# A change to a kernel

A Trainium2 kernel in Tile for eight cores. Each change is traced through the code before it is run; then its result is given, and at the end why.

## The inputs

From the reference program:

~~~python
kernel_name = 'mk_recurrent_d1_jaxref_r8_d59457'
~~~

The reference program's inputs, by name, type and shape, before any split over the cores:

~~~text
L0_attn_x: bfloat16 [4, 1024, 256]
L0_attn_l_q1: bfloat16 [8]
L0_attn_l_k1: bfloat16 [8]
L0_attn_l_q2: bfloat16 [8]
L0_attn_l_k2: bfloat16 [8]
L0_attn_wq: bfloat16 [512, 256]
L0_attn_wk: bfloat16 [512, 256]
L0_attn_wv: bfloat16 [256, 256]
L0_attn_wo: bfloat16 [256, 256]
L0_ffn_router_weight: bfloat16 [8, 256]
L0_ffn_router_bias: bfloat16 [8]
L0_ffn_gate_up_proj: bfloat16 [8, 256, 512]
L0_ffn_gate_up_proj_bias: bfloat16 [8, 512]
L0_ffn_down_proj: bfloat16 [8, 256, 256]
L0_ffn_down_proj_bias: bfloat16 [8, 256]
~~~

## The kernel

This version passes the check below. Lines that stand in the diff are not repeated here, as marked.

~~~python
import math
from contextlib import ExitStack
import ml_dtypes
import numpy as np
import concourse.bass as bass
import concourse.tile as tile
from concourse import mybir
from concourse.kernels.custom_comms.mesh import tile_mesh_allgather_device
BF = mybir.dt.bfloat16
F16 = mybir.dt.float16
F32 = mybir.dt.float32
I32 = mybir.dt.int32
ALU = mybir.AluOpType
AF = mybir.ActivationFunctionType
AX = mybir.AxisListType
L_INIT = 0.8 - 0.6 * math.exp(-0.3)
SCALE = 1.0 / math.sqrt(32.0)
T7 = math.tanh(0.851 * 7.0)
RSQRT_MAGIC = 0x5F3759DF
Y_LO, Y_HI = 1e-29, 1e32
def input_shard_spec():
    return {"L0_attn_x": (("core_a", "core_b"), None, None)}
def _consts():
    ident = np.eye(128, dtype=np.float32)
    tris, nats, natf = [], [], []
    for par in (0, 1):
        kg = np.arange(128)
        qg = 2 * np.arange(64) + par
        vis = kg[:, None] <= qg[None, :]
        tris.append(np.concatenate([vis, vis], 1).astype(np.float32))
        nats.append(np.concatenate([np.where(vis.T, 0.0, -1e30)] * 2, 0).astype(np.float32))
        vf = np.arange(256)[None, :] <= (2 * np.arange(128) + par)[:, None]
        natf.append(np.where(vf, 0.0, -1e30).astype(np.float32))
    return ident, np.stack(tris), np.stack(nats), np.stack(natf)
def _rsqrt(nc, pool, y, v, shape, tag, iters):
    a = pool.tile(shape, F32, name=f"{tag}_a", tag=f"{tag}_a")
    nc.vector.tensor_scalar(y.bitcast(I32), v.bitcast(I32), -0.5, float(RSQRT_MAGIC), ALU.mult, ALU.add)
    for _ in range(iters):
        nc.vector.scalar_tensor_tensor(a[:], y, -0.5, y, ALU.mult, ALU.mult)
        nc.vector.tensor_tensor(a[:], a[:], v, ALU.mult)
        nc.vector.scalar_tensor_tensor(y, a[:], 1.5, y, ALU.add, ALU.mult)
def kernel(tc, ins, outs):
    nc = tc.nc
    V, A, G, PE, SP = nc.vector, nc.scalar, nc.gpsimd, nc.tensor, nc.sync
    ident_np, tri_np, nat_np, natf_np = _consts()
    bf = ml_dtypes.bfloat16
    c_ident = nc.inline_tensor(ident_np.astype(bf), name="c_ident")
    c_tri = nc.inline_tensor(tri_np.astype(bf), name="c_tri")
    c_nat = nc.inline_tensor(nat_np.astype(bf), name="c_nat")
    c_natf = nc.inline_tensor(natf_np.astype(bf), name="c_natf")
    x_in = ins["L0_attn_x"]
    out = outs[0]
    with ExitStack() as es:
        cp = es.enter_context(tc.tile_pool(name="cp", bufs=1))
        wk = es.enter_context(tc.tile_pool(name="wk", bufs=2))
        ps_sc = es.enter_context(tc.tile_pool(name="ps_sc", bufs=2, space=bass.MemoryType.PSUM))
        ps_1 = es.enter_context(tc.tile_pool(name="ps_1", bufs=1, space=bass.MemoryType.PSUM))
        dp = es.enter_context(tc.tile_pool(name="dp", bufs=1, space=bass.MemoryType.DRAM))
        def sc_tile():
            return ps_sc.tile([128, 2, 512], F32, name="sc", tag="sc")
        junk = cp.tile([128, 512], BF, name="junk")
        V.memset(junk[:], 0.0)
        jk = cp.tile([128, 1], F32, name="jk")
        V.memset(jk[:], 1.0)
        eps = cp.tile([128, 1], F32, name="eps")
        V.memset(eps[:], 1e-5)
        A.activation(jk[:], jk[:], AF.Sqrt)
        def warm(n):
# ... lines 69 to 75 stand in the diff
            SP.dma_start(xs[:, 2 * i:2 * i + 2], xv[:, 2 * i:2 * i + 2])
        ident = cp.tile([128, 128], BF, name="ident")
        A.dma_start(ident[:], c_ident[:, :])
        wq_n = cp.tile([128, 4, 256], BF, name="wq_n")
        wk_n = cp.tile([128, 4, 256], BF, name="wk_n")
        wv_n = cp.tile([128, 2, 256], BF, name="wv_n")
        wo_n = cp.tile([128, 2, 256], BF, name="wo_n")
        A.dma_start(wq_n[:], ins["L0_attn_wq"].rearrange("(t p) d -> p t d", p=128))
        A.dma_start(wk_n[:], ins["L0_attn_wk"].rearrange("(t p) d -> p t d", p=128))
        A.dma_start(wv_n[:], ins["L0_attn_wv"].rearrange("(t p) d -> p t d", p=128))
        par = SP.partition_id() & 1
        parv = V.partition_id() & 1
        nat = cp.tile([128, 128], BF, name="nat")
        tri = cp.tile([128, 128], BF, name="tri")
        SP.dma_start(nat[:], c_nat[bass.ds(par, 1)].rearrange("o p c -> (o p) c"))
        SP.dma_start(tri[:], c_tri[bass.ds(par, 1)].rearrange("o p c -> (o p) c"))
        rw_n = cp.tile([8, 256], BF, name="rw_n")
        SP.dma_start(rw_n[:], ins["L0_ffn_router_weight"][:, :])
        rb = cp.tile([8, 1], BF, name="rb")
        SP.dma_start(rb[:], ins["L0_ffn_router_bias"][:].unsqueeze(1))
        gu_in, dn_in = ins["L0_ffn_gate_up_proj"], ins["L0_ffn_down_proj"]
        gw = cp.tile([128, 8, 2, 512], BF, name="gw", tag="big")
        gb = cp.tile([128, 8, 512], BF, name="gb")
        dw = cp.tile([128, 8, 2, 256], BF, name="dw")
        gwm = cp.tile([128, 8, 2, 512], F16, name="gwm")
        gub = cp.tile([8, 512], BF, name="gub")
        gu16 = cp.tile([8, 512], F16, name="gu16")
        SP.dma_start(gub[:], ins["L0_ffn_gate_up_proj_bias"][:, :])
        gud = dp.tile([8, 512], F16, name="gud")
        G.tensor_copy(gu16[:, 0:512:2], gub[:, 0:512:2])
        G.tensor_scalar(gu16[:, 1:512:2], gub[:, 1:512:2], 1.0, None, ALU.add)
        SP.dma_start(gud[:], gu16[:])
        for e0 in (0, 2, 4, 6):
            es_ = slice(e0, e0 + 2)
            SP.dma_start(gb[:, es_], gu_in[e0:e0 + 2, 127, :].unsqueeze(0).to_broadcast([128, 2, 512]))
            SP.dma_start(gw[:, es_], gu_in[e0:e0 + 2].rearrange("e (h p) c -> p e h c", p=128))
            if e0 == 0:
                SP.dma_start(gwm[127:128, :, 0, :], gud[:].unsqueeze(0))
            SP.dma_start(dw[:, es_], dn_in[e0:e0 + 2].rearrange("e (h p) c -> p e h c", p=128))
            if e0 == 0:
                dnb = cp.tile([8, 256], BF, name="dnb")
                SP.dma_start(dnb[:], ins["L0_ffn_down_proj_bias"][:, :])
                lv = cp.tile([128, 4, 8], BF, name="lv")
                for i, n in enumerate(["L0_attn_l_q1", "L0_attn_l_k1", "L0_attn_l_q2", "L0_attn_l_k2"]):
                    SP.dma_start(lv[:, i], ins[n][:].partition_broadcast(128))
            if e0 == 2:
                SP.dma_start(wo_n[:], ins["L0_attn_wo"].rearrange("(t p) d -> p t d", p=128))
        xo = cp.tile([128, 4, 256], BF, name="xo")
        SP.dma_start(xo[:], x_in[0].rearrange("(m p two) d -> two p m d", m=4, two=2)[bass.ds(par, 1)].rearrange("o p m d -> (o p) m d"))
        natf = cp.tile([128, 256], BF, name="natf")
        SP.dma_start(natf[:], c_natf[bass.ds(par, 1)].rearrange("o p c -> (o p) c"))
        id16 = cp.tile([128, 128], F16, name="id16")
        G.tensor_copy(id16[:], ident[:])
        P0 = cp.tile([128, 16, 256], BF, name="P0")
        vv = cp.tile([128, 8, 8, 33], F16, name="vv")
        G.memset(vv[:, :, :, 32:33], 1.0)
        onesc = cp.tile([128, 128], F32, name="onesc")
        G.memset(onesc[:], -1.6 * SCALE / (128.0 * 8.0))
# ... lines 134 to 151 stand in the diff
        ve = cp.tile([128, 8], F32, name="ve")
        xn = cp.tile([128, 8, 256], F16, name="xn")
        xnT = cp.tile([128, 2, 8, 128], F16, name="xnT")
        xoT = cp.tile([128, 2, 512], F16, name="xoT")
        xoM = cp.tile([128, 2, 512], F16, name="xoM")
# ... lines 157 to 230 stand in the diff
            pb = psb[:].bitcast(BF).rearrange("p a b -> p (a b)").rearrange("p (g c q) -> p g c q", g=16, c=2)
            for r in range(4):
                for u in range(2):
                    PE.transpose(pb[:, 2 * r + u].rearrange("p c q -> p (c q)"), pn[:, r, u, :], ident[:])
            for c in range(2):
                V.tensor_copy(P0[:, :, 128:192].rearrange("p (u c r) q -> p c r u q", u=2, c=2)[:, c], pb[:, 0:8, c, :].rearrange("p (r u) q -> p r u q", u=2))
        def moe_weights(e, eng):
            for h, n in ((0, 127), (1, 128)):
                eng.tensor_tensor(gwm[0:n, e, h], gw[0:n, e, h], gb[0:n, e], ALU.subtract)
        gate = cp.tile([128, 4, 256], F16, name="gate")
        W = cp.tile([128, 8, 512], F16, name="W")
        wT = cp.tile([8, 512], F16, name="wT")
        dnb2 = cp.tile([8, 256], BF, name="dnb2")
        rwT = cp.tile([128, 2, 8], F16, name="rwT")
        wd = dp.tile([8, 512], F16, name="wd")
        def router_weights():
            rwm = cp.tile([8, 256], F16, name="rwm")
            rwf = cp.tile([8, 1], F32, name="rwf")
            G.tensor_copy(rwf[:], rw_n[:, 127:128])
            G.tensor_scalar(rwm[:], rw_n[:], rwf[:], None, ALU.subtract)
            G.tensor_copy(rwm[:, 127:128], rb[:])
            psr = ps_1.tile([128, 512], F32, name="psU", tag="psU")
            prv = psr[:].bitcast(F16)
            for h in range(2):
# ... lines 255 to 292 stand in the diff
            for dst, off in ((G_, 0), (U_, 1)):
                for m in range(2):
                    cols = bass.ds(256 * m + off, 128, 2)
                    for h in range(2):
                        PE.matmul(dst[:, m, :], gwm[:, e, h, cols], xoM[:, h, 256 * c:256 * c + 256], start=h == 0, stop=h == 1)
            th = wk.tile([128, 2, 256], F16, name="th")
            A.activation(th[:], G_[:], AF.Tanh, scale=0.851)
            V.tensor_scalar(th[:], th[:], T7, 1.0, ALU.min, ALU.add)
            gl = wk.tile([128, 2, 256], F16, name="gl")
            V.scalar_tensor_tensor(gl[:], G_[:], 7.0, th[:], ALU.min, ALU.mult)
            uc = wk.tile([128, 2, 256], F16, name="uc")
            V.tensor_scalar(uc[:], U_[:], 8.0, -6.0, ALU.min, ALU.max)
            uw = wk.tile([128, 2, 256], F16, name="uw")
# ... lines 306 to 314 stand in the diff
            th = wk.tile([128, 2, 256], F32, name="sth")
# ... lines 316 to 328 stand in the diff
            Pr[m] = [cp.tile([128, 2, 256 * (m + 1)], BF, name=f"P{m}_{i}") for i in range(NR)]
            for tl in Pr[m]:
                G.memset(tl[:, :, 0:64], 0.0)
        cnt = {1: 0, 2: 0, 3: 0}
        def pair_scores(m, pr):
            t, r0 = pr // 2, 2 * (pr % 2)
            if m == 0:
                P = P0[:, 2 * pr:2 * pr + 2, :]
            else:
                P = Pr[m][cnt[m] % NR]
                cnt[m] += 1
                P = P[:]
            order = [2 * m + 1, 2 * m] + list(range(2 * m))
            nb = (len(order) + 3) // 4
            for b in range(nb):
                blk = order[4 * b:4 * b + 4]
                ps = sc_tile()
                for i, j in enumerate(blk):
                    for r2 in range(2):
                        r = r0 + r2
                        lo = 64 if (j == 2 * m + 1 or m == 0) else 0
                        PE.matmul(ps[:, r2, 128 * i + lo:128 * i + 128], kT[32 * r:32 * r + 32, t, 128 * j:128 * j + 128],
                                  qT[32 * r:32 * r + 32, t, 128 * m + lo:128 * m + 128], start=True, stop=True, tile_position=(32 * r, 0))
                if m == 0:
                    A.activation(P.rearrange("p r (b x) -> p r b x", b=2)[:, :, :, 64:128], ps[:, :, 0:256].rearrange("p r (b x) -> p r b x", b=2)[:, :, :, 64:128], AF.Exp, bias=cb[:], scale=SCALE)
                    V.tensor_tensor(P[:, :, 64:128], P[:, :, 64:128], tri[:, 0:64].unsqueeze(1).to_broadcast([128, 2, 64]), ALU.mult)
                else:
                    lo = 64 if b == 0 else 0
                    n = 128 * len(blk)
                    A.activation(P[:, :, 512 * b + lo:512 * b + n], ps[:, :, lo:n], AF.Exp, bias=cb[:], scale=SCALE)
                    if b == 0:
                        V.tensor_tensor(P[:, :, 64:192], P[:, :, 64:192], tri[:].unsqueeze(1).to_broadcast([128, 2, 128]), ALU.mult)
            return P, order
        def pair_av(av, P, order, pr):
            for r2 in range(2):
                hv = (2 * pr + r2) % 8
                for i, j in enumerate(order):
                    PE.matmul(av[:, hv, :], P[:, r2, 128 * i:128 * i + 128], vv[:, j, hv, :], start=i == 0, stop=i == len(order) - 1)
# ... lines 367 to 373 stand in the diff
            le = cp.tile([128, 2], F32, name="le")
            V.tensor_tensor(lp[:], lv[:, 0:4:2], lv[:, 1:4:2], ALU.mult)
# ... lines 376 to 388 stand in the diff
                o2 = wk.tile([128, 8, 32], F32, name="o2")
                V.tensor_tensor(o2[:], av[:, :, 0:32], rs[:].unsqueeze(2).to_broadcast([128, 8, 32]), ALU.mult)
                V.tensor_tensor(om[:], om[:], o2[:], ALU.add)
            return om
        def attn_out(m, om):
            sq = wk.tile([128, 64, 4], F32, name="sq")
            omf = om[:].rearrange("p h d -> p (h d)")
            G.tensor_tensor(sq[:].rearrange("p g k -> p (g k)"), omf, omf, ALU.mult)
            ms = wk.tile([128, 64], F32, name="ms")
            V.tensor_reduce(ms[:], sq[:], AX.X, ALU.add)
            V.tensor_scalar(ms[:], ms[:], 0.25, 1e-6, ALU.mult, ALU.add)
            rr = wk.tile([128, 64], F32, name="rr")
            _rsqrt(nc, wk, rr[:], ms[:], [128, 64], "rms", 2)
            on = wk.tile([128, 64, 4], F16, name="on")
            V.tensor_tensor(on[:], omf.rearrange("p (g k) -> p g k", k=4), rr[:].unsqueeze(2).to_broadcast([128, 64, 4]), ALU.mult)
            pst = ps_1.tile([128, 8, 33], F32, name="psA", tag="psA")
            ptv = pst[:].rearrange("p a b -> p (a b)").bitcast(F16)
            onf = on[:].rearrange("p g k -> p (g k)")
            for h in range(2):
                PE.transpose(ptv[:, 128 * h:128 * h + 128], onf[:, 128 * h:128 * h + 128], id16[:])
            oT = wk.tile([128, 2, 128], F16, name="oT")
            V.tensor_copy(oT[:].rearrange("p a b -> p (a b)"), ptv[:, 0:256])
# ... lines 411 to 429 stand in the diff
            for half in range(2):
                av = ps_1.tile([128, 8, 33], F32, name="psA", tag="psA")
                for hv in range(8):
                    g = 8 * half + hv
                    t, r = g // 4, g % 4
                    ps = sc_tile()
                    pf = ps[:].rearrange("p a b -> p (a b)")
                    for j in range(nb):
                        PE.matmul(pf[:, 128 * j:128 * j + 128], qT[32 * r:32 * r + 32, t, 128 * m:128 * m + 128],
                                  kT[32 * r:32 * r + 32, t, 128 * j:128 * j + 128], start=True, stop=True, tile_position=(32 * r, 0))
                    fs = sm[:].rearrange("p a b c -> p (a b c)")
                    if m:
                        V.tensor_copy(fs[:, 0:256 * m], pf[:, 0:256 * m])
                    V.tensor_tensor(fs[:, 256 * m:256 * m + 256], pf[:, 256 * m:256 * m + 256], natf[:], ALU.add)
                    fm = wk.tile([128, 1], F32, name="fm")
                    V.tensor_reduce(fm[:], fs[:, 0:128 * nb], AX.X, ALU.max)
                    V.tensor_scalar(fs[:, 0:128 * nb], fs[:, 0:128 * nb], fm[:], None, ALU.subtract)
                    fp = pn[:].rearrange("p a b c -> p (a b c)")
                    A.activation(fp[:, 0:128 * nb], fs[:, 0:128 * nb], AF.Exp, scale=SCALE)
                    pst = sc_tile()
                    ptb = pst[:].bitcast(BF).rearrange("p a b -> p (a b)")
                    for j in range(nb):
                        PE.transpose(ptb[:, 128 * j:128 * j + 128], fp[:, 128 * j:128 * j + 128], ident[:])
                    ft = Pr[3][0][:, 0, :]
# ... lines 454 to 460 stand in the diff
        ov = out.rearrange("b (m p two) d -> m p b two d", m=4, two=2)
        def finish(ms):
            ms_ = slice(ms[0], ms[-1] + 1)
            for m in ms:
                tmp = wk.tile([128, 256], F16, name="tmp")
                V.tensor_tensor(tmp[:], satt[:, m], gate[:, m], ALU.mult)
                V.tensor_tensor(send[:, m, :], tmp[:], xo[:, m, :], ALU.add)
            with tc.collective(replica_groups=[list(range(8))], shared_outs=[every[:, m] for m in ms], sems=len(ms)) as cc:
                for i, m in enumerate(ms):
                    cc.remote_dma_broadcast_einops(every[:, m], send[:, m], remote_sem=cc.sems[i], repeat="R p f -> S p R f")
                for i, m in enumerate(ms):
                    cc.wait_inc(cc.sems[i], 16, acquire=[every[:, m]])
            for m in ms:
                SP.dma_start(ov[m], every[:, m].rearrange("p (b two) d -> p b two d", two=2))
        def guard(ms):
            n = len(ms)
            ok = wk.tile([128, 16 * n], F32, name="ok")
            okn = wk.tile([128, 1], F32, name="okn")
            flag = wk.tile([1, 1], I32, name="flag")
            Yf = Y[:, ms[0]:ms[-1] + 1].rearrange("p m u h -> p (m u h)")
            V.tensor_scalar(ok[:], Yf, Y_LO, None, ALU.is_ge)
            V.scalar_tensor_tensor(ok[:], Yf, Y_HI, ok[:], ALU.is_le, ALU.mult)
            V.tensor_reduce(okn[:], ok[:], AX.X, ALU.add)
            psf = ps_1.tile([128, 8, 33], F32, name="psA", tag="psA")
            PE.matmul(psf[0:1, 0, 0:1], okn[:], ones[:, 0:1], start=True, stop=True)
            V.tensor_copy(flag[:], psf[0:1, 0, 0:1])
            cnt_ok = nc.values_load(flag[0:1, 0:1], min_val=0, max_val=2048 * n)
            with tc.If(cnt_ok < 2048 * n, preferred_fallthrough_block=False):
                for m in ms:
                    attn_tile_exact(m)
        moe = moe_gen()
        state = {"w": 0.0, "r": 0}
        def advance(w, per, off, top):
            state["w"] += w
# ... lines 495 to 528 stand in the diff
        finish((2, 3))
~~~

## The check

Each version is built for the chip and then run in the instruction-level simulator with its race detector on. The run must end, and the outputs must be finite and agree with the reference within bounds. A version can fail by a data race, a semaphore race, a deadlock, NaN or inf, wrong values, a read of memory that it has not written, or a refusal by the build. The simulator fills memory that was never written with NaN and refuses most reads of bytes that still belong to an earlier tile. Tile gives a tile its slot at its first write; tiles of one tag take their slots in the order in which the code first writes them, while other ready work may be reordered; a deadlock over slots is found when the kernel is built.

## Change 1, to the kernel above

~~~diff
--- before.py
+++ after.py
@@ -69,7 +69,6 @@
             ps = ps_1.tile([128, 512], F32, name="psA", tag="psA")
             for _ in range(n):
                 PE.matmul(ps[:], junk[:, 0:128], junk[:], start=True, stop=True)
-        warm(8)
         xv = x_in[0].rearrange("(j p) d -> p j d", p=128)
         xs = cp.tile([128, 8, 256], BF, name="xs")
         for i in range(4):
@@ -134,18 +133,16 @@
         ones = cp.tile([128, 128], F32, name="ones")
         G.memset(ones[:], 1.0)
         G.memset(P0[:, :, 0:64], 0.0)
-        def transpose_weight(src, nt, name, scale=None):
-            dst = cp.tile([128, 2, nt * 128], F16 if scale else BF, name=name)
-            for h in range(2):
-                ps = sc_tile()
-                pv = ps[:].bitcast(BF).rearrange("p a b -> p (a b)")
-                for t in range(nt):
-                    PE.transpose(pv[:, t * 128:(t + 1) * 128], src[:, t, h * 128:(h + 1) * 128], ident[:])
-                A.activation(dst[:, h, :], pv[:, 0:nt * 128], AF.Copy, scale=scale or 1.0)
-            return dst
-        wqT = transpose_weight(wq_n, 4, "wqT")
-        wkT = transpose_weight(wk_n, 4, "wkT")
-        wvT = transpose_weight(wv_n, 2, "wvT")
+        def weight_to_psum(src, nt, h):
+            ps = sc_tile()
+            pv = ps[:].bitcast(BF).rearrange("p a b -> p (a b)")
+            for t in range(nt):
+                PE.transpose(pv[:, t * 128:(t + 1) * 128], src[:, t, h * 128:(h + 1) * 128], ident[:])
+            return pv
+        wqT = cp.tile([128, 2, 512], BF, name="wqT")
+        wkT = cp.tile([128, 2, 512], BF, name="wkT")
+        wvT = cp.tile([128, 2, 256], BF, name="wvT")
+        woT = cp.tile([128, 2, 256], F16, name="woT")
         st = cp.tile([128, 8, 6], F32, name="st")
         mv = cp.tile([128, 8, 2], F32, name="mv")
         rstd = cp.tile([128, 8], F32, name="rstd")
@@ -157,74 +154,126 @@
         G.memset(xoM[96:128, 0, :], 1.0)
         kT = cp.tile([128, 4, 1024], F16, name="kT")
         qT = cp.tile([128, 4, 512], F16, name="qT")
-        def ln_half(half):
-            js = range(4 * half, 4 * half + 4)
-            sl = slice(4 * half, 4 * half + 4)
-            hs = slice(512 * half, 512 * half + 512)
-            os_ = slice(256 * half, 256 * half + 256)
+        def stats(*js):
             for j in js:
                 V.bn_stats(st[:, j], xs[:, j])
+        def aggr(*js):
             for j in js:
                 V.bn_aggr(mv[:, j], st[:, j])
+        def std(half):
+            sl = slice(4 * half, 4 * half + 4)
             A.activation(ve[:, sl], mv[:, sl, 1], AF.Sqrt, bias=eps[:])
-            V.reciprocal(rstd[:, sl], ve[:, sl])
+        def normalize(*js):
             for j in js:
                 V.tensor_scalar(xn[:, j], xs[:, j], mv[:, j, 0:1], rstd[:, j:j + 1], ALU.subtract, ALU.mult)
-            ps = sc_tile()
+        def xn_to_psum(half, ps):
             pv = ps[:].bitcast(F16).rearrange("p a b -> p (a b)").rearrange("p (h c) -> p h c", h=2)
-            for h in range(2):
-                for jj, j in enumerate(js):
-                    PE.transpose(pv[:, h, jj * 128:(jj + 1) * 128], xn[:, j, h * 128:(h + 1) * 128], id16[:])
-                V.tensor_copy(xoT[:, h, os_], pv[:, h, bass.ds(parv, 256, 2)])
-                A.copy(xnT[:, h, sl, :], pv[:, h, 0:512].rearrange("p (j c) -> p j c", j=4))
-        def proj_half(half):
-            hs = slice(512 * half, 512 * half + 512)
-            os_ = slice(256 * half, 256 * half + 256)
-            psq = [ps_1.tile([128, 2, 256], F32, name=n, tag=n) for n in ("psG", "psU")]
-            for t in (0, 2, 1, 3):
+            for jj in range(4):
                 for h in range(2):
-                    PE.matmul(psq[t % 2][:, t // 2, :], wqT[:, h, t * 128:(t + 1) * 128], xoT[:, h, os_], start=h == 0, stop=h == 1)
+                    PE.transpose(pv[:, h, jj * 128:(jj + 1) * 128], xn[:, 4 * half + jj, h * 128:(h + 1) * 128], id16[:])
+            return pv
+        def one_bank(n):
+            return ps_1.tile([128, 2, 256], F32, name=n, tag=n)
+        mx = cp.tile([128, 4, 2], F32, name="mx")
+        mxs = cp.tile([128, 1], F32, name="mxs")
+        sm = cp.tile([128, 4, 2, 128], F32, name="sm")
+        pn = cp.tile([128, 4, 2, 128], BF, name="pn")
+        cb = cp.tile([128, 1], F32, name="cb")
+        ET = mybir.EngineType
+        with tc.manual_schedule(engines={ET.PE, ET.Activation, ET.DVE}):
+            warm(8)
+            stats(0, 1, 2, 3)
+            aggr(0, 1, 2, 3)
+            std(0)
+            pwq = [weight_to_psum(wq_n, 4, h) for h in range(2)]
+            for h in range(2):
+                A.copy(wqT[:, h, :], pwq[h][:, 0:512])
+            stats(4)
+            V.reciprocal(rstd[:, 0:4], ve[:, 0:4])
+            normalize(0, 1, 2, 3)
+            warm(2)
+            pwk = [weight_to_psum(wk_n, 4, h) for h in range(2)]
+            for h in range(2):
+                A.copy(wkT[:, h, :], pwk[h][:, 0:512])
+            stats(5, 6)
+            pv = xn_to_psum(0, one_bank("psY"))
+            pwv = [weight_to_psum(wv_n, 2, h) for h in range(2)]
+            for h in range(2):
+                V.tensor_copy(xoT[:, h, 0:256], pv[:, h, bass.ds(parv, 256, 2)])
+                A.copy(xnT[:, h, 0:4, :], pv[:, h, 0:512].rearrange("p (j c) -> p j c", j=4))
+            stats(7)
+            aggr(4, 5, 6, 7)
+            std(1)
+            for h in range(2):
+                A.copy(wvT[:, h, :], pwv[h][:, 0:256])
+            A.activation(jk[:], jk[:], AF.Exp)
+            psq = [one_bank(n) for n in ("psG", "psU")]
+            for i in range(2):
+                for t in (i, i + 2):
+                    for h in range(2):
+                        PE.matmul(psq[i][:, t // 2, :], wqT[:, h, t * 128:(t + 1) * 128], xoT[:, h, 0:256], start=h == 0, stop=h == 1)
+            V.reciprocal(rstd[:, 4:8], ve[:, 4:8])
+            normalize(4, 5)
+            psk = []
             for i in range(2):
                 ps = sc_tile()
+                psk.append(ps)
                 for t2 in range(2):
                     t = i + 2 * t2
                     for h in range(2):
-                        PE.matmul(ps[:, t2, :], wkT[:, h, t * 128:(t + 1) * 128], xnT[:, h, 4 * half:4 * half + 4, :], start=h == 0, stop=h == 1)
-                V.tensor_copy(qT[:, i::2, os_], psq[i][:])
-                A.copy(kT[:, i::2, hs], ps[:])
-        def proj_v(half):
-            ps = sc_tile()
+                        PE.matmul(ps[:, t2, :], wkT[:, h, t * 128:(t + 1) * 128], xnT[:, h, 0:4, :], start=h == 0, stop=h == 1)
+                V.tensor_copy(qT[:, i::2, 0:256], psq[i][:])
+            A.copy(kT[:, 0::2, 0:512], psk[0][:])
+            V.tensor_copy(kT[:, 1::2, 0:128], psk[1][:, :, 0:128])
+            A.copy(kT[:, 1::2, 128:512], psk[1][:, :, 128:512])
+            pse = []
+            for r in range(4):
+                n = ("psA", "psY", "psG", "psU")[r]
+                ps = one_bank(n)
+                pse.append(ps)
+                PE.matmul(ps[:, 0], ident[:], nat[:].unsqueeze(1).to_broadcast([128, 2, 128]), start=True, stop=False)
+            for u in range(2):
+                for c in range(2):
+                    t = 2 * u + c
+                    for r in range(4):
+                        PE.matmul(pse[r][64 * c:64 * c + 64, 0, 128 * u:128 * u + 128], qT[32 * r:32 * r + 32, t, 0:64], kT[32 * r:32 * r + 32, t, 0:128], start=False, stop=u == 1, tile_position=(32 * r, 64 * c))
+            psv = sc_tile()
             for jj in range(4):
                 for h in range(2):
-                    PE.matmul(ps[:, jj // 2, 256 * (jj % 2):256 * (jj % 2) + 256], xnT[:, h, 4 * half + jj, :], wvT[:, h, :], start=h == 0, stop=h == 1)
-            A.copy(vv[:, 4 * half:4 * half + 4, :, 0:32], ps[:].rearrange("p b (u h d) -> p (b u) h d", u=2, h=8))
-        warm(12)
-        ln_half(0)
-        proj_half(0)
-        mx = cp.tile([128, 4, 2], F32, name="mx")
-        sm = cp.tile([128, 4, 2, 128], F32, name="sm")
-        pn = cp.tile([128, 4, 2, 128], BF, name="pn")
-        cb = cp.tile([128, 1], F32, name="cb")
-        pse = []
-        for r in range(4):
-            n = ("psG", "psU", "psA", "psY")[r]
-            ps = ps_1.tile([128, 2, 128], F32, name=n, tag=n)
-            pse.append(ps)
-            PE.matmul(ps[:], ident[:], nat[:].unsqueeze(1).to_broadcast([128, 2, 128]), start=True, stop=False)
-        for u in range(2):
-            for c in range(2):
-                t = 2 * u + c
-                for r in range(4):
-                    PE.matmul(pse[r][64 * c:64 * c + 64, u, :], qT[32 * r:32 * r + 32, t, 0:64], kT[32 * r:32 * r + 32, t, 0:128], start=False, stop=u == 1, tile_position=(32 * r, 64 * c))
-        for r in range(4):
-            V.tensor_reduce(mx[:, r], pse[r][:], AX.X, ALU.max)
-        mxs = cp.tile([128, 1], F32, name="mxs")
-        V.tensor_reduce(mxs[:], mx[:], AX.XY, ALU.add)
-        for r in range(4):
-            V.tensor_tensor(sm[:, r], pse[r][:], mx[:, r].unsqueeze(2).to_broadcast([128, 2, 128]), ALU.subtract)
-        psc = ps_1.tile([128, 512], F32, name="psG", tag="psG")
-        PE.matmul(psc[:, 0:1], onesc[:], mxs[:], start=True, stop=True)
-        V.tensor_copy(cb[:], psc[:, 0:1])
+                    PE.matmul(psv[:, jj // 2, 256 * (jj % 2):256 * (jj % 2) + 256], xnT[:, h, jj, :], wvT[:, h, :], start=h == 0, stop=h == 1)
+            A.copy(vv[:, 0:4, :, 0:32], psv[:].rearrange("p b (u h d) -> p (b u) h d", u=2, h=8))
+            for r in range(4):
+                V.tensor_reduce(mx[:, r], pse[r][:, 0].rearrange("p (u k) -> p u k", u=2), AX.X, ALU.max)
+            V.tensor_reduce(mxs[:], mx[:], AX.XY, ALU.add)
+            V.tensor_tensor(sm[:, 0], pse[0][:, 0].rearrange("p (u k) -> p u k", u=2), mx[:, 0].unsqueeze(2).to_broadcast([128, 2, 128]), ALU.subtract)
+        def cb_and_rest():
+            PE.matmul(pse[0][:, 1, 0:1], onesc[:], mxs[:], start=True, stop=True)
+            V.tensor_copy(cb[:], pse[0][:, 1, 0:1])
+            for r in range(1, 4):
+                V.tensor_tensor(sm[:, r], pse[r][:, 0].rearrange("p (u k) -> p u k", u=2), mx[:, r].unsqueeze(2).to_broadcast([128, 2, 128]), ALU.subtract)
+        def half1_x():
+            normalize(6, 7)
+            pv = xn_to_psum(1, one_bank("psY"))
+            for h in range(2):
+                V.tensor_copy(xoT[:, h, 256:512], pv[:, h, bass.ds(parv, 256, 2)])
+                A.copy(xnT[:, h, 4:8, :], pv[:, h, 0:512].rearrange("p (j c) -> p j c", j=4))
+        def half1_k(t):
+            ps = ps_1.tile([128, 512], F32, name="psG", tag=("psG", "psU")[t % 2])
+            for h in range(2):
+                PE.matmul(ps[:], wkT[:, h, t * 128:(t + 1) * 128], xnT[:, h, 4:8, :], start=h == 0, stop=h == 1)
+            A.copy(kT[:, t, 512:1024], ps[:])
+        def half1_q(i):
+            ps = one_bank("psY")
+            for t in (i, i + 2):
+                for h in range(2):
+                    PE.matmul(ps[:, t // 2, :], wqT[:, h, t * 128:(t + 1) * 128], xoT[:, h, 256:512], start=h == 0, stop=h == 1)
+            V.tensor_copy(qT[:, i::2, 256:512], ps[:])
+        def half1_v(i):
+            ps = one_bank("psY")
+            for jj in range(2):
+                for h in range(2):
+                    PE.matmul(ps[:, jj, :], xnT[:, h, 4 + 2 * i + jj, :], wvT[:, h, :], start=h == 0, stop=h == 1)
+            A.copy(vv[:, 4 + 2 * i:6 + 2 * i, :, 0:32], ps[:].rearrange("p u (h d) -> p u h d", h=8))
         def first_rows():
             A.activation(pn[:], sm[:], AF.Exp, scale=SCALE)
             psb = sc_tile()
@@ -255,38 +304,40 @@
                 PE.transpose(prv[:, 8 * h:8 * h + 8], rwm[:, h * 128:(h + 1) * 128], id16[0:8, 0:8])
             V.tensor_copy(rwT[:], prv[:, 0:16].rearrange("p (h e) -> p h e", h=2))
             V.tensor_scalar(dnb2[:], dnb[:], 2.0, None, ALU.mult)
-        def router(half):
-            os_ = slice(256 * half, 256 * half + 256)
-            G.tensor_copy(xoM[0:127, 0, os_], xoT[0:127, 0, os_])
-            G.tensor_copy(xoM[:, 1, os_], xoT[:, 1, os_])
+        def router():
+            for half in range(2):
+                os_ = slice(256 * half, 256 * half + 256)
+                G.tensor_copy(xoM[0:127, 0, os_], xoT[0:127, 0, os_])
+                G.tensor_copy(xoM[:, 1, os_], xoT[:, 1, os_])
             psr = ps_1.tile([128, 512], F32, name="psU", tag="psU")
-            for m in range(2):
+            for m in range(4):
                 for h in range(2):
-                    PE.matmul(psr[:, 8 * m:8 * m + 8], xoM[:, h, 256 * half + 128 * m:256 * half + 128 * m + 128], rwT[:, h, :], start=h == 0, stop=h == 1)
-            lg = wk.tile([128, 2, 8], F32, name="lg")
-            V.tensor_copy(lg[:], psr[:, 0:16].rearrange("p (m e) -> p m e", m=2))
-            t8 = wk.tile([128, 2, 8], F32, name="t8")
-            for m in range(2):
+                    PE.matmul(psr[:, 8 * m:8 * m + 8], xoM[:, h, 128 * m:128 * m + 128], rwT[:, h, :], start=h == 0, stop=h == 1)
+            lg = cp.tile([128, 4, 8], F32, name="lg")
+            V.tensor_copy(lg[:], psr[:, 0:32].rearrange("p (m e) -> p m e", m=4))
+            t8 = cp.tile([128, 4, 8], F32, name="t8")
+            for m in range(4):
                 V.max(t8[:, m], lg[:, m])
-            wgt = wk.tile([128, 2, 8], F32, name="wgt")
-            msk = wk.tile([128, 2, 8], F32, name="msk")
-            V.tensor_tensor(wgt[:], lg[:], t8[:, :, 0:1].to_broadcast([128, 2, 8]), ALU.subtract)
-            V.tensor_tensor(msk[:], lg[:], t8[:, :, 1:2].to_broadcast([128, 2, 8]), ALU.is_ge)
+            wgt = cp.tile([128, 4, 8], F32, name="wgt")
+            msk = cp.tile([128, 4, 8], F32, name="msk")
+            V.tensor_tensor(wgt[:], lg[:], t8[:, :, 0:1].to_broadcast([128, 4, 8]), ALU.subtract)
+            V.tensor_tensor(msk[:], lg[:], t8[:, :, 1:2].to_broadcast([128, 4, 8]), ALU.is_ge)
             A.activation(wgt[:], wgt[:], AF.Exp)
             V.tensor_tensor(wgt[:], wgt[:], msk[:], ALU.mult)
-            wsum = wk.tile([128, 2], F32, name="wsum")
+            wsum = cp.tile([128, 4], F32, name="wsum")
             V.tensor_reduce(wsum[:], wgt[:], AX.X, ALU.add)
             V.tensor_scalar(wsum[:], wsum[:], 2.0, None, ALU.mult)
             V.reciprocal(wsum[:], wsum[:])
-            wg16 = wk.tile([128, 2, 8], F16, name="wg16")
-            V.tensor_tensor(wg16[:], wgt[:], wsum[:].unsqueeze(2).to_broadcast([128, 2, 8]), ALU.mult)
+            wg16 = cp.tile([128, 4, 8], F16, name="wg16")
+            V.tensor_tensor(wg16[:], wgt[:], wsum[:].unsqueeze(2).to_broadcast([128, 4, 8]), ALU.mult)
             psr = ps_1.tile([128, 512], F32, name="psU", tag="psU")
             prv = psr[:].bitcast(F16)
-            for m in range(2):
+            for m in range(4):
                 PE.transpose(prv[0:8, m * 128:(m + 1) * 128], wg16[:, m], id16[:])
-            V.tensor_copy(wT[:, os_], prv[0:8, 0:256])
-            SP.dma_start(wd[:, os_], wT[:, os_])
-            SP.dma_start(W[:, :, os_], wd[:, os_].unsqueeze(0).to_broadcast([128, 8, 256]))
+            V.tensor_copy(wT[:], prv[0:8, 0:512])
+            SP.dma_start(wd[:], wT[:])
+            SP.dma_start(W[:, :, 0:256], wd[:, 0:256].unsqueeze(0).to_broadcast([128, 8, 256]))
+            SP.dma_start(W[:, :, 256:512], wd[:, 256:512].unsqueeze(0).to_broadcast([128, 8, 256]))
         def moe_round(c, e, psy):
             G_ = ps_1.tile([128, 2, 256], F32, name="psG", tag="psG")
             U_ = ps_1.tile([128, 2, 256], F32, name="psU", tag="psU")
@@ -306,9 +357,10 @@
             G.tensor_tensor(uw[:], uc[:], W[:, e, 256 * c:256 * c + 256].unsqueeze(1).to_broadcast([128, 2, 256]), ALU.mult)
             ac = wk.tile([128, 2, 256], F16, name="ac")
             V.tensor_tensor(ac[:], uw[:], gl[:], ALU.mult)
+            yield
             for tt in range(2):
                 for m in range(2):
-                    PE.matmul(psy[:, tt, :], ac[:, m, 128 * tt:128 * tt + 128], dw[:, e, m, :], start=(e == 0 and m == 0 and tt == 0), stop=False)
+                    PE.matmul(psy[c][:, tt, :], ac[:, m, 128 * tt:128 * tt + 128], dw[:, e, m, :], start=(e == 0 and m == 0 and tt == 0), stop=False)
         def moe_end(c, psy):
             for tt in range(2):
                 PE.matmul(psy[:, tt, :], wT[:, 256 * c + 128 * tt:256 * c + 128 * tt + 128], dnb2[:], start=False, stop=tt == 1)
@@ -316,13 +368,28 @@
             A.activation(th[:], psy[:], AF.Tanh, scale=0.5)
             V.scalar_tensor_tensor(gate[:, 2 * c:2 * c + 2], th[:], 1.0, psy[:], ALU.add, ALU.mult)
         def moe_gen():
+            back = None
+            psy = {}
             for c in (0, 1):
-                psy = ps_1.tile([128, 2, 256], F32, name="psY", tag="psY")
                 for e in range(8):
-                    moe_round(c, e, psy)
-                    if e == 7:
-                        moe_end(c, psy)
+                    if e == 0:
+                        psy[c] = None
+                    fr = moe_round(c, e, psy)
+                    next(fr)
+                    if back:
+                        moe_back(back, psy)
+                    back = (c, e, fr)
+                    if (c, e) == (1, 7):
+                        moe_back(back, psy)
                     yield
+        def moe_back(back, psy):
+            c, e, fr = back
+            if e == 0:
+                psy[c] = ps_1.tile([128, 2, 256], F32, name="psY", tag="psY")
+            for _ in fr:
+                pass
+            if e == 7:
+                moe_end(c, psy[c])
         NR = 4
         Pr = {}
         for m in (1, 2, 3):
@@ -367,7 +434,6 @@
         satt = cp.tile([128, 4, 256], F16, name="satt")
         Y = cp.tile([128, 4, 2, 8], F32, name="Y")
         nlam = cp.tile([128, 1], F32, name="nlam")
-        late = {}
         def lam():
             lp = cp.tile([128, 2, 8], F32, name="lp")
             ls = cp.tile([128, 2], F32, name="ls")
@@ -376,13 +442,18 @@
             V.tensor_reduce(ls[:], lp[:], AX.X, ALU.add)
             A.activation(le[:], ls[:], AF.Exp)
             V.tensor_scalar(nlam[:], le[:, 1:2], le[:, 0:1], -L_INIT, ALU.subtract, ALU.add)
-            late["woT"] = transpose_weight(wo_n, 2, "woT", scale=0.5 * (1.0 - L_INIT))
-        def half_out(m, half, av, om):
+            for h in range(2):
+                ps = one_bank("psY")
+                pv = ps[:].bitcast(BF).rearrange("p a b -> p (a b)")
+                for t in range(2):
+                    PE.transpose(pv[:, t * 128:(t + 1) * 128], wo_n[:, t, h * 128:(h + 1) * 128], ident[:])
+                A.activation(woT[:, h, :], pv[:, 0:256], AF.Copy, scale=0.5 * (1.0 - L_INIT))
+        def half_out(m, half, av, om, pool=None):
             V.tensor_copy(Y[:, m, half], av[:, :, 32])
             rs = wk.tile([128, 8], F32, name="rs")
             V.reciprocal(rs[:], Y[:, m, half])
             if half == 0:
-                om = wk.tile([128, 8, 32], F32, name="om")
+                om = (pool or wk).tile([128, 8, 32], F32, name="om")
                 V.tensor_tensor(om[:], av[:, :, 0:32], rs[:].unsqueeze(2).to_broadcast([128, 8, 32]), ALU.mult)
             else:
                 V.tensor_scalar(rs[:], rs[:], nlam[:], None, ALU.mult)
@@ -411,19 +482,28 @@
             pss = ps_1.tile([128, 8, 33], F32, name="psA", tag="psA")
             psv = pss[:].rearrange("p a b -> p (a b)")[:, 0:256]
             for h in range(2):
-                PE.matmul(psv, oT[:, h, :], late["woT"][:, h, :], start=h == 0, stop=h == 1)
+                PE.matmul(psv, oT[:, h, :], woT[:, h, :], start=h == 0, stop=h == 1)
             V.tensor_copy(satt[:, m, :], psv)
-        def attn_tile(m):
-            om = None
-            for half in range(2):
-                av = ps_1.tile([128, 8, 33], F32, name="psA", tag="psA")
-                for pp in range(4):
-                    pr = 4 * half + pp
+        def attn_gen():
+            back = []
+            av = om = None
+            units = [(m, pr) for m in (1, 0, 2, 3) for pr in range(8)]
+            for n in range(len(units) + 1):
+                if n < len(units):
+                    m, pr = units[n]
                     P, order = pair_scores(m, pr)
+                    back.append((m, pr, P, order))
+                if n:
+                    m, pr, P, order = back.pop(0)
+                    if pr % 4 == 0:
+                        av = ps_1.tile([128, 8, 33], F32, name="psA", tag="psA")
                     pair_av(av, P, order, pr)
-                    yield
-                om = half_out(m, half, av, om)
-            attn_out(m, om)
+                    if pr % 4 == 3:
+                        om = half_out(m, pr // 4, av, om)
+                    if pr == 7:
+                        attn_out(m, om)
+                if n < len(units):
+                    yield units[n]
         def attn_tile_exact(m):
             om = None
             nb = 2 * m + 2
@@ -454,7 +534,7 @@
                     V.tensor_copy(ft[:, 0:128 * nb], ptb[:, 0:128 * nb])
                     for j in range(nb):
                         PE.matmul(av[:, hv, :], ft[:, 128 * j:128 * j + 128], vv[:, j, hv, :], start=j == 0, stop=j == nb - 1)
-                om = half_out(m, half, av, om)
+                om = half_out(m, half, av, om, cp)
             attn_out(m, om)
         send = cp.tile([128, 4, 256], BF, name="send")
         every = cp.tile([128, 4, 8, 256], BF, name="every", tag="big")
@@ -495,34 +575,25 @@
             while state["r"] < top and state["w"] >= state["r"] * per + off:
                 next(moe)
                 state["r"] += 1
-        proj_v(0)
-        router_weights()
-        router(0)
-        first_rows()
+        sched = {
+            (1, 0): [cb_and_rest],
+            (1, 1): [half1_x],
+            (1, 2): [router_weights, router],
+            (1, 3): [lambda: [half1_k(t) for t in range(4)]],
+            (1, 4): [lambda: [half1_q(i) for i in range(2)]],
+            (1, 5): [lambda: [half1_v(i) for i in range(2)], first_rows],
+            (1, 6): [lam],
+            (2, 4): [lambda: guard((0, 1)), lambda: finish((0, 1))],
+        }
         for e in range(8):
             moe_weights(e, G)
-        ln_half(1)
-        for m in (1, 0):
-            for i, _ in enumerate(attn_tile(m)):
-                if m == 1 and i == 1:
-                    proj_half(1)
-                if m == 1 and i == 2:
-                    proj_v(1)
-                if m == 1 and i == 3:
-                    lam()
-                if m == 1 and i == 5:
-                    router(1)
-                advance(2 * m + 3, 7.5, 10, 8)
-        while state["r"] < 8:
-            next(moe)
-            state["r"] += 1
-        guard((0, 1))
-        state["w"] = 0
-        for m in (2, 3):
-            for i, _ in enumerate(attn_tile(m)):
-                advance(2 * m + 3, 14.0, 14.0 * -8 + 8, 14)
-                if m == 2 and i == 0:
-                    finish((0, 1))
+        for m, pr in attn_gen():
+            for f in sched.get((m, pr), ()):
+                f()
+            if m == 1 and pr >= 4 or m == 0:
+                advance(1.0, 1.4, 0, 8)
+            elif m >= 2:
+                advance(1.0, 2.0, -4, 14)
         guard((2, 3))
         for _ in moe:
             pass
~~~

### Trace

1. The diff, hunk by hunk.
- `warm(8)` is removed after `warm` and moved into the new block (tag psA).
- `transpose_weight` becomes `weight_to_psum` (tag sc). wqT, wkT, wvT and woT become plain cp tiles.
- `ln_half`, `proj_half` and `proj_v` are split into small helpers. A block under `tc.manual_schedule` for PE, Activation and DVE does half 0 and the row statistics. `cb_and_rest`, `half1_x`, `half1_k`, `half1_q` and `half1_v` are defined for later (psA, psY, psG, psU).
- `router` handles four m at once, with cp tiles.
- `moe_round` becomes a front and a back with a `yield` between; `moe_back` makes `psy[c]` (psY).
- `lam` transposes wo through psY, and `half_out` takes a pool.
- `attn_tile` becomes `attn_gen`, which issues the scores of unit n before the AV of unit n-1.
- `attn_tile_exact` passes cp.
- The driver becomes a `sched` table keyed by unit.

2. PSUM space. The sc tag has 2 slots of [128,2,512] F32, 4 KiB each, so 4 banks. psA, psG, psU and psY take one bank each. The total stays at 8; `one_bank` is 2 KiB. This closes.

3. Does the in-order block wait on itself? On sc the sequence is pwq[0], pwq[1], pwk[0], pwk[1], pwv[0], pwv[1], psk[0], psk[1], psv.
- pwk needs the `A.copy(wqT...)` pair, which is earlier in ACT's order.
- pwv needs the wkT copies. psk needs the wvT copies, issued before `A.activation(jk[:], jk[:], AF.Exp)`.
- psv needs `A.copy(kT[:, 0::2, 0:512], psk[0][:])`, which waits only for earlier matmuls.
- On V, `reciprocal(rstd[:, 0:4])` follows `std(0)`, and ACT issues `std(0)` before any copy.

Every wait points backwards, so no cycle exists here.

4. Banks in the block. `psk[1]` is read by V (`[:, :, 0:128]`) and ACT (`128:512`) over the same banks. These are accesses to one tile from two engines, which Tile serializes by bank. The `pse` tiles use one bank per r, so different row tiles write different banks. The identity matmul with `start=True` covers columns 0:256 on all partitions. The later `start=False` matmuls then add where bits are set, as the Trainium skill's PSUM page requires of an accumulation group. The output `ps[:, 0]` is [128,256] against a moving [128,2,128], 256 columns on both sides. This closes.

5. `PE.matmul(pse[0][:, 1, 0:1], onesc[:], mxs[:], start=True, stop=True)` reuses the psA bank. It clears bits, not data, and the only remaining use of `pse[0][:, 0]`, the write of `sm[:, 0]`, was issued earlier in the block. `mxs` is written before it. The matmul itself is sound.

6. When does `cb` get its value? The only writer shown is `V.tensor_copy(cb[:], pse[0][:, 1, 0:1])`, now inside `cb_and_rest`. Before the change, that copy stood in the straight-line code ahead of all attention. In the new block `cb = cp.tile([128, 1], F32, name="cb")` creates the tile and nothing writes it: `warm` through `V.tensor_tensor(sm[:, 0], ...)` contains no store to cb.

7. First trip of the driver. `for m, pr in attn_gen():` first advances the generator. With n = 0, `units[0]` is (1, 0), and `P, order = pair_scores(m, pr)` is called directly; `pair_scores` is not a generator. For m = 1, `order` is [3, 2, 0, 1], nb = 1, b = 0, lo = 64, n = 512. After 8 score matmuls it issues `A.activation(P[:, :, 512 * b + lo:512 * b + n], ps[:, :, lo:n], AF.Exp, bias=cb[:], scale=SCALE)`. Only then does `yield units[n]` return (1, 0) to the loop, and `sched[(1, 0)]` calls `cb_and_rest`.

So in the code's order, the first Exp reads cb before its first write. Could Tile sort this out? Dependencies come from the access history in traced order. The read has no earlier writer to depend on, and the later copy becomes a write after that read. The scheduler may not move the copy ahead of the activation. Moreover a tile receives its slot at its first write, so at this read cb has no slot with valid contents.

8. Could another line write cb earlier? The router, `moe_weights` and the memsets touch other names. The driver's only call between the block and the loop that issues instructions is `moe_weights(e, G)`, which writes gwm. The suspicion therefore follows through to a failure. It does not hinge on timing: all 128 partitions of the bias operand are unwritten on every schedule.

9. Second trip, for comparison. With n = 1, `pair_scores(1, 1)` comes after `cb_and_rest` and reads a valid cb. The fault is confined to the first unit.

10. The remaining schedule entries. (1,1) `half1_x` writes xnT and `xoT[:, h, 256:512]` before (1,2) `router` reads xoT into xoM. (1,3), (1,4) and (1,5) produce kT, qT and vv for half 1, needed from m = 2. `first_rows` at (1,5) fills `P0[:, :, 128:192]` before the first AV of m = 0, and after all of sm is written at (1,0).

11. `lam` at (1,6) first-writes psY while `psy[0]` is accumulating. At (1,4) w = 1.0 and round 0's front is issued. At (1,5) w = 2.0 ≥ 1.4, so round 1's front is issued and round 0's back claims psY. lam's transposes then wait for `moe_end(0)`, which is traced at (2,0), where w = 13 ≥ 12 starts round 8.

Does the MoE need lam? Its rounds use psG, psU, W, gwm and dw, and none of them reads woT or nlam. Outside the manual block other ready work may be reordered, and `moe_end(0)` is traced before the `guard` at (2,4). A long stall is possible, but no dependency cycle appears.

12. `moe_gen` tail. c = 1, e = 7 is drained by `if (c, e) == (1, 7)`, so all 16 backs run. `psy[1]` is first written after `moe_end(0)` was issued. `om` on the exact path in cp is a fresh tag with a small footprint. These close.

13. Weighing. The one fault certain on every schedule is the read of `cb[:]` by the first attention Exp ahead of its only write. It would be met at the first attention unit, before any output forms. Its form is a read of memory never written; a build that stops because cb has no slot at that read would be another face of the same fault. The psY wait ranks below it and is not seen to close a cycle. The forecast is failure by an unwritten read.

Verdict before the run: it reads memory that it has not written, or goes out of bounds (chance of passing: 4 in 100).

### Result

The version read memory that it had not written, or went out of bounds.

~~~text
concourse.bass_interp.WorkerFailure: Worker process crashed during simulation: 1 (exit code 1), 2 (exit code 1), 3 (exit code 1), 4 (exit code 1), 5 (exit code 1), 6 (exit code 1), 7 (exit code 1), 8 (exit code 1)
Worker 1 raised RuntimeError: Attempt to read data for sbuf tensor cb_206 (id: 52) accessed memory that's uninitialized
(The other workers' errors are in this exception's `raised`, and on stderr.)
~~~

## Trying a fix

Steps 6 and 7 found it: `cb_206` is the `cb` tile read as `bias=cb[:]` in `pair_scores(1, 0)`, before `sched[(1, 0)]` calls `cb_and_rest`. The repair can trace `cb_and_rest` before `attn_gen` is first advanced; calling it just ahead of the loop keeps its body whole.

~~~diff
--- before.py
+++ after.py
@@ -577,5 +577,4 @@
                 state["r"] += 1
         sched = {
-            (1, 0): [cb_and_rest],
             (1, 1): [half1_x],
             (1, 2): [router_weights, router],
@@ -588,4 +587,5 @@
         for e in range(8):
             moe_weights(e, G)
+        cb_and_rest()
         for m, pr in attn_gen():
             for f in sched.get((m, pr), ()):
~~~

The copy into `cb` now precedes every Exp that takes it as bias, so Tile records a read after a write. `mxs` and all four `pse` tiles are ready by then, no tile is added, and the psA and psY claims keep their order. The remaining risk is a fault the crash hid; the wait of `lam` for `psy[0]` needs only MoE rounds for its release, so no cycle is expected. Chance of passing: 82 in 100.

The patched version passed the check.

The pass confirms that the hoisted call supplies `cb` in time and that the psY wait of `lam` closes no cycle; nothing was run on a chip. The patch cures the fault. It gives up the placing of `cb_and_rest` behind the first scores. The first Exp needs its matmul and its copy into `cb`, but not the three subtractions, which are now traced ahead of those scores as well. So it was not the whole of `cb_and_rest` that had to move: a narrower patch, not run, would hoist only the matmul and the copy and leave the subtractions at `(1, 0)`.

## Why change 1 failed

The rule is the checker's, stated in the check: no read of memory that the version has not written. Tile takes dependencies from the traced order, so a write traced later is no producer for the read. Before the change, `V.tensor_copy(cb[:], psc[:, 0:1])` stood in straight-line code ahead of `attn_tile`, and that order protected the Exp.

A chip would be harmed too (not run): by the Trainium skill's page "ScalarE: Activation LUTs", ACTIVATE computes func(scale * in + bias), so stale SBUF bytes would enter as the bias of the first unit's exponentials.

The trace in hindsight. The forecast was right, and step 7 decided it. The result settles that the build did not stop on the missing slot that step 13 allowed for.

Step 10 holds for the version it traces; in the patched version sm is completed before the loop. Step 6 places `cb = cp.tile([128, 1], F32, name="cb")` in the new block; the line stands just before `with tc.manual_schedule`, which does not alter the argument.

The psY stall doubted in step 11 is not a second fault: the same `lam` entry at (1, 6) stands in the patched version, and that version ended its run.

Step 8's "on every schedule" rests on Tile's traced order and agrees with the result.

To carry over. When straight-line code is moved into a table run from the body of a generator loop, check for each entry what the generator issues before the yield at which that entry is called, and whether any of it reads what that entry is the first to write. Here the first yield already decides it.
